# A change to a kernel

A Trainium2 kernel in raw Bass. Each change is traced through the code before it is run; then its result is given, and at the end why.

## The inputs

From the reference program:

~~~python
kernel_name = 'mk_conv_preact_d4_conv_nchw64_r2_196aa5'
~~~

The reference program's inputs, by name, type and shape:

~~~text
x: float32 [4, 32, 64, 64]
L0_conv_W: float32 [1, 1, 9216, 16]
L0_conv_pw: float32 [16, 32, 1, 1]
L0_conv_pb: float32 [16]
L0_conv_cw: float32 [16, 16, 3, 3]
L0_conv_cb: float32 [16]
L1_conv_weights: float32 [32, 32, 9]
L1_conv_tap_offsets: float32 [9, 2]
L2_conv_gk1: float32 [4, 16, 32, 4, 4]
L2_conv_gk2: float32 [4, 1, 16, 1, 1]
L2_conv_w1: float32 [4, 32, 32, 3, 3]
L2_conv_b1: float32 [4, 32]
L2_conv_gamma1: float32 [4, 32]
L2_conv_beta1: float32 [4, 32]
L2_conv_w2: float32 [4, 32, 32, 3, 3]
L2_conv_b2: float32 [4, 32]
L2_conv_gamma2: float32 [4, 32]
L2_conv_beta2: float32 [4, 32]
L3_conv_w1: float32 [10, 32, 32, 3, 3]
L3_conv_w2: float32 [10, 32, 32, 3, 3]
L3_conv_alpha: float32 [10]
L3_conv_bn1_gamma: float32 [32]
L3_conv_bn1_beta: float32 [32]
L3_conv_bn1_mean: float32 [32]
L3_conv_bn1_var: float32 [32]
L3_conv_bn2_gamma: float32 [32]
L3_conv_bn2_beta: float32 [32]
L3_conv_bn2_mean: float32 [32]
L3_conv_bn2_var: float32 [32]
~~~

## The kernel

This version passes the check below. Parts that the changes do not touch are left out, as marked.

~~~python
from contextlib import ExitStack
import concourse.bass as bass
from concourse import mybir
F32 = mybir.dt.float32
F32R = mybir.dt.float32r
ALU = mybir.AluOpType
ACT = mybir.ActivationFunctionType
AX = mybir.AxisListType
B, C, H, W = 4, 32, 64, 64
P = B * C
PIX = H * W
E0 = 16
NE = 4
NM = 10
TAPS = 9
PW = W + 2
PH = 68
CH = 512
NCH = PIX // CH
CR = CH // W
EPS = 1e-5
SPAN = 2 * PW + 2
S0 = CH + SPAN - 2
TAIL = H * PW - NCH * CH
R1 = 2 * CR + 3
CROWS = 8
REP = H - CROWS + 1
QI = CROWS + 2
NPIX = B * PIX
PB, CB, B1, G1, BE1, B2, G2, BE2 = 0, 1, 2, 3, 4, 5, 9, 13
N1G, N1B, N1M, N1V, N2G, N2B, N2M, N2V, AL, DY, DX = 17, 18, 19, 20, 21, 22, 23, 24, 25, 35, 44
NPAR = 53
def build(nc, x, w0, pw, cw, w1, w2a, w2b, w3a, w3b, par, out):
    ctx = ExitStack()
    with ctx:
        cursor = [nc.sbuf_base]
        def sb(name, shape, dt=F32, at=None):
            size = 4
            for n in shape[1:]:
                size *= n
            size = -(-size // 32) * 32
            if at is None:
                at = -(-cursor[0] // 32) * 32
                cursor[0] = at + size
            return nc.alloc_sbuf_tensor_at(name, shape, dt, offset=at), at, at + size
        def sem(name):
            return ctx.enter_context(nc.semaphore(name))
        X = sb("X", [P, PIX])[0]
        U = sb("U", [P, PIX])[0]
        IMG = sb("IMG", [P, PH * PW])[0]
        PAR = sb("PAR", [P, NPAR])[0]
        ST = sb("ST", [P, NCH, 6])[0]
        MV = sb("MV", [P, 2])[0]
        VE = sb("VE", [P, 1])[0]
        RS = sb("RS", [P, 1])[0]
        NMR = sb("NMR", [P, 1])[0]
        MHALF = sb("MHALF", [P, 4])[0]
        WE = sb("WE", [P, 4, C])[0]
        W1R = sb("W1R", [P, C, TAPS])[0]
        CO = sb("CO", [P, 4, TAPS])[0]
        CX = sb("CX", [P, TAPS])[0]
        XG = sb("XG", [P, 1])[0]
        CT = sb("CT", [P, TAPS])[0]
        WT = sb("WT", [P, C, TAPS])[0]
        W2A = sb("W2A", [96, 3, NE * C])[0]
        W2B = sb("W2B", [96, NE, 3, C])[0]
        W3A = sb("W3A", [96, 3 * C])[0]
        W3B = sb("W3B", [96, 3 * C])[0]
        AVG = sb("AVG", [P, B, C])[0]
        CI = sb("CI", [P, 7 * PW + 4])[0]
        ID = sb("ID", [P, P])[0]
# ... lines 72 to 74 left out
        LO = sb("LO", [P, PH * PW], F32R)[0]
        P1 = sb("P1", [P, PH * PW])[0]
        HS = [sb(f"HS{i}", [P, B, S0], F32R)[0] for i in range(2)]
        LS = [sb(f"LS{i}", [P, B, S0], F32R)[0] for i in range(2)]
        WA = sb("WA", [P, 3, CH], F32R)[0]
        WB = sb("WB", [96, 3, CH], F32R)[0]
        WC = sb("WC", [P, 2, CH], F32R)[0]
        RA, ra_at, _ = sb("RA", [P, 3, CH])
        RC = sb("RC", [P, 2, CH])[0]
        PWB = sb("PWB", [P, 2, B, E0])[0]
        CWB = sb("CWB", [P, 6, B, E0])[0]
        PARA = sb("PARA", [P, 5, CH])[0]
        PT = sb("PT", [P, 4 * CH + 64], at=ra_at)[0]
        PROD = [sb(f"PROD{i}", [P, CH])[0] for i in range(2)]
        RED = [sb(f"RED{i}", [P, P])[0] for i in range(2)]
        WR3 = sb("WR3", [96, NM, 3 * C])[0]
        WR3B = sb("WR3B", [96, NM, 3 * C])[0]
# ... lines 92 to 94 left out
        SK = [sb(f"SK{i}", [P, B, R1 * PW])[0] for i in range(2)]
        H1 = sb("H1", [P, B * QI * PW + 4])[0]
        SH = sb("SH", [P, NE, B * QI * PW])[0]
        CS = sb("CS", [96, B, 7 * PW])[0]
        Z = sb("Z", [P, NE, CH])[0]
        T2 = [sb(f"T2{i}", [P, CH])[0] for i in range(4)]
        IMG2 = sb("IMG2", [P, PH * PW])[0]
# ... lines 102 to 104 left out
        Q2 = sb("Q2", [P, 8, NE])[0]
        NA = sb("NA", [P, NE, 3])[0]
        AS = sb("AS", [P, 3])[0]
        OT = [sb(f"OT{i}", [P, CH])[0] for i in range(4)]
        assert cursor[0] <= hi_end
        ps = [ctx.enter_context(nc.psum_tensor(f"ps{i}", [P, CH], F32)) for i in range(8)]
        x_in = [sem(f"x_in{i}") for i in range(4)]
        w_pw, w_cw, w_main, w_par, w_l1, w_l2, w_l3 = (sem(f"w_{n}") for n in ("pw", "cw", "main", "par", "l1", "l2", "l3"))
        zeroed = sem("zeroed")
        wsplit = sem("wsplit")
        wl1_ready = sem("wl1_ready")
        wl3_ready = sem("wl3_ready")
# ... lines 117 to 119 left out
        rstd_ready = sem("rstd_ready")
        coef_ready = sem("coef_ready")
# ... lines 122 to 131 left out
        t_done = sem("t_done")
# ... lines 133 to 136 left out
        img_v = sem("img_v")
        img_a = sem("img_a")
        strip1 = [sem(f"strip1_{i}") for i in range(2)]
        c1_done = sem("c1_done")
        x2_done = sem("x2_done")
        ci_done = sem("ci_done")
        u2_done = sem("u2_done")
        cs_ready = sem("cs_ready")
        k1_done = sem("k1_done")
        sh1_ready = sem("sh1_ready")
        h1_done = sem("h1_done")
        sh_ready = sem("sh_ready")
        k2_done = sem("k2_done")
        bm_ready = sem("bm_ready")
        bm_done = sem("bm_done")
        sh2_ready = sem("sh2_ready")
        z_done = sem("z_done")
        as_ready = sem("as_ready")
        xa_done = sem("xa_done")
        strip3 = [sem(f"strip3_{i}") for i in range(2)]
        c3_done = sem("c3_done")
        g_done = sem("g_done")
        strip4 = [sem(f"strip4_{i}") for i in range(2)]
        c4_done = sem("c4_done")
        t4_done = sem("t4_done")
# ... lines 162 to 165 left out
        nmr_done = sem("nmr_done")
# ... lines 167 to 169 left out
        def rows(ap, r, n, c=1, w=W):
            return ap[:, r * PW:(r + n) * PW].rearrange("p (r c) -> p r c", c=PW)[:, :, c:c + w]
        block = ctx.enter_context(nc.Block())
        @block.sync
        def _(sp):
# ... lines 175 to 184 left out
            sp.dma_start(W2A[:, :, :], w2a).then_inc(w_l2, 16)
            sp.dma_start(W2B[:, :, :, :], w2b).then_inc(w_l2, 16)
# ... lines 187 to 190 left out
            def strip_block0(s, half, n):
                for b in range(B):
                    pb = slice(32 * b, 32 * b + 32)
                    hs, ls = HS[half], LS[half]
                    copies = [(hs, g, HI, g, n + 2 * PW) for g in range(3)] + [(hs, 3, LO, 0, n + 2 * PW)]
                    copies += [(ls, g, LO, off, n + 2 * PW if g < 2 else n) for g, off in enumerate((1, 2, PW + 1, PW + 2))]
                    for dst, g, src, off, m in copies:
                        sp.dma_start(dst[32 * g:32 * g + 32, b, 0:m].bitcast(F32),
                                     src[pb, bass.ds(s * CH + off, m)].bitcast(F32)).then_inc(strip0[half], 16)
# ... lines 200 to 209 left out
            def strips(stack, ready, img, groups, n_rows, need, free):
                for s in range(4):
                    need(s)
                    if s >= 2:
                        free(s)
                    for b in range(B):
                        for g in range(groups):
                            a = 2 * s * CR * PW + g
                            sp.dma_start(stack[s % 2][32 * g:32 * g + 32, b, 0:n_rows * PW], img[32 * b:32 * b + 32, a:a + n_rows * PW]).then_inc(ready[s % 2], 16)
            def need_img(base):
                def need(s):
                    last = min(2 * s + 2, NCH - 1)
                    sp.wait_ge(img_v, 4 * base + last // 2 + 1)
                    sp.wait_ge(img_a, 4 * base + (last + 1) // 2)
                return need
            strips(SK, strip1, IMG, 4, R1, need_img(0), lambda s: sp.wait_ge(c1_done, 2 * (s - 1)))
            sp.wait_ge(ci_done, 1)
            for b in range(B):
                for g in range(3):
                    sp.dma_start(CS[32 * g:32 * g + 32, b, :], CI[32 * b:32 * b + 32, g:g + 7 * PW]).then_inc(cs_ready, 16)
            sp.wait_ge(h1_done, 5)
            for e in range(NE):
                for g in range(3):
                    sp.dma_start(SH[32 * g:32 * g + 32, e, :], H1[32 * e:32 * e + 32, g:g + B * QI * PW]).then_inc(sh_ready, 16)
            strips(SK, strip3, IMG, 3, R1 - 1, need_img(1), lambda s: sp.wait_ge(c3_done, 2 * (s - 1)))
            def need4(s):
                sp.wait_ge(g_done, min(2 * s + 3, NCH))
                if s == 0:
                    sp.wait_ge(c3_done, NCH - 2)
                if s == 1:
                    sp.wait_ge(c3_done, NCH)
            strips(SK, strip4, IMG2, 3, R1 - 1, need4, lambda s: sp.wait_ge(c4_done, 2 * (s - 1)))
# ... lines 242 to 247 left out
        def _(gp):
            n = [0]
            def step(ins):
                n[0] += 1
                ins.then_inc(pstep, 1)
                gp.wait_ge(pstep, n[0])
# ... lines 254 to 264 left out
            gp.memset(CI[:, :], 0.0).then_inc(zeroed, 1)
            def rstd(k):
                gp.wait_ge(var_ready, k)
                gp.tensor_tensor(RS[:, :], VE[:, :], MHALF[:, 0:1], ALU.pow).then_inc(rstd_ready, 1)
            rstd(1)
# ... lines 270 to 302 left out
            gp.memset(MHALF[:, 1:2], 1.0).then_inc(wl1_ready, 1)
            gp.wait_ge(w_l3, 32)
            for raw, eff in ((WR3, W3A), (WR3B, W3B)):
                step(gp.tensor_scalar(eff[:, :], raw[:, 0, :], PAR[0:96, AL:AL + 1], None, ALU.mult))
                for e in range(1, NM):
                    step(gp.tensor_scalar(raw[:, e, :], raw[:, e, :], PAR[0:96, AL + e:AL + e + 1], None, ALU.mult))
                    step(gp.tensor_tensor(eff[:, :], eff[:, :], raw[:, e, :], ALU.add))
# ... lines 310 to 316 left out
            gp.memset(MHALF[:, 2:3], 1.0).then_inc(wl3_ready, 1)
            rstd(2)
            gp.memset(H1[:, :], 0.0).then_inc(zeroed, 1)
            gp.memset(IMG2[:, :], 0.0).then_inc(zeroed, 1)
            rstd(3)
            gp.wait_ge(bm_ready, 1)
            gp.tensor_tensor(Q2[:, 7, 1:2], Q2[:, 7, 0:1], MHALF[:, 0:1], ALU.pow).then_inc(bm_done, 1)
            gp.wait_ge(bm_ready, 4)
            for e in range(NE):
                ins = gp.tensor_tensor(Q2[:, 4, e:e + 1], Q2[:, 3, e:e + 1], MHALF[:, 0:1], ALU.pow)
            ins.then_inc(bm_done, 1)
# ... lines 328 to 334 left out
        def _(act):
# ... lines 336 to 366 left out
            def normalise(base):
                act.wait_ge(coef_ready, base + 1)
                for k in range(1, NCH, 2):
                    act.activation(rows(IMG, 1 + k * CR, CR), X[:, k * CH:(k + 1) * CH].rearrange("p (r c) -> p r c", c=W), ACT.Identity,
                                   bias=NMR[:, 0:1], scale=RS[:, 0:1]).then_inc(img_a, 1)
            normalise(0)
            act.wait_ge(coef_ready, 2)
            act.activation(U[:, :], X[:, :], ACT.Identity, bias=NMR[:, 0:1], scale=RS[:, 0:1]).then_inc(u2_done, 1)
            act.wait_ge(sh1_ready, 1)
            act.wait_ge(zeroed, 16)
            h4 = H1[:, 0:B * QI * PW].rearrange("p (b r c) -> p b r c", b=B, c=PW)
            for r in range(3):
                ins = act.activation(h4[:, :, 6 + r, 1:1 + W], h4[:, :, 6 + r, 1:1 + W], ACT.Relu, bias=Q2[:, 7, 3:4])
            ins.then_inc(h1_done, 1)
            for b in range(B):
                act.activation(h4[:, b, 1:6, 1:1 + W], ps[b][:, 0:5 * W].rearrange("p (r c) -> p r c", c=W), ACT.Relu,
                               bias=Q2[:, 7, 3:4], scale=Q2[:, 7, 2:3]).then_inc(h1_done, 1)
# ... lines 384 to 386 left out
            act.wait_ge(as_ready, 1)
            xin = X[:, 6 * W:(H - 1) * W].rearrange("p (r c) -> p r c", c=W)
            act.activation(xin[:, :, 1:W - 1], xin[:, :, 1:W - 1], ACT.Identity, bias=AS[:, 1:2]).then_inc(xa_done, 1)
            act.activation(xin[:, :, 0:1], xin[:, :, 0:1], ACT.Identity, bias=AS[:, 0:1]).then_inc(xa_done, 1)
            act.activation(xin[:, :, W - 1:W], xin[:, :, W - 1:W], ACT.Identity, bias=AS[:, 2:3]).then_inc(xa_done, 1)
            act.wait_ge(coef_ready, 3)
            for k in range(1, NCH, 2):
                act.activation(rows(IMG, 1 + k * CR, CR), X[:, k * CH:(k + 1) * CH].rearrange("p (r c) -> p r c", c=W), ACT.Identity,
                               bias=NMR[:, 0:1], scale=RS[:, 0:1]).then_inc(img_a, 1)
            act.wait_ge(wl3_ready, 1)
            for k in range(NCH):
# ... lines 398 to 404 left out
        def _(pe):
# ... lines 406 to 431 left out
            def tile(half, t, b):
                px = lambda s, off, k=P: s[half][0:k, b, off + t * P:off + (t + 1) * P]
                for dy in range(3):
                    pe.matmul(ps[b][:, :], px(HS, dy * PW), WA[:, dy, :], start=(dy == 0), stop=False)
                    pe.matmul(ps[b][:, :], px(HS, dy * PW, 96), WB[:, dy, :], start=False, stop=False)
                pe.matmul(ps[b][:, :], px(LS, 0), WC[:, 0, :], start=False, stop=False)
                pe.matmul(ps[b][:, :], px(LS, 2 * PW, 64), WC[0:64, 1, :], start=False, stop=True).then_inc(t_done, 1)
            def back(half, t, g, strip, first=False):
                pe.wait_ge(red_done, 4 * g + 4)
                if t == 0 and not first:
                    pe.wait_ge(d_done, strip - 1)
                pe.transpose(ps[4 + half][:, t * P:(t + 1) * P], RED[t % 2][:, :], ID[:, :]).then_inc(tr_done, 1)
# ... lines 444 to 466 left out
            def conv(stack, ready, wt, groups, slots, done, free):
                for s in range(4):
                    pe.wait_ge(ready[s % 2], 16 * B * groups * (s // 2 + 1))
                    for cc in range(2):
                        k = 2 * s + cc
                        if k >= 4:
                            free(k)
                        for y in range(slots):
                            for b in range(B):
                                ins = pe.matmul(ps[k % 4][32 * b:32 * b + 32, :], wt(y), rows(stack[s % 2][0:32 * groups, b, :], cc * CR + y, CR, 0),
                                                start=(y == 0), stop=(y == slots - 1))
                        ins.then_inc(done, 1)
            pe.wait_ge(wl1_ready, 1)
            conv(SK, strip1, lambda y: WE[:, y, :], 4, 4, c1_done, lambda k: pe.wait_ge(x2_done, k - 3))
            pe.wait_ge(w_l2, 32)
            pe.wait_ge(cs_ready, 16 * 12)
            pe.wait_ge(x2_done, NCH)
            for b in range(B):
                for dy in range(3):
                    ins = pe.matmul(ps[b][:, 0:5 * W], W2A[:, dy, :], rows(CS[:, b, :], dy, 5, 0), start=(dy == 0), stop=(dy == 2))
                ins.then_inc(k1_done, 1)
            pe.wait_ge(sh_ready, 16 * 12)
            for e in range(NE):
                for dy in range(3):
                    for b in range(B):
                        a = b * QI * PW
                        ins = pe.matmul(ps[e][32 * b:32 * b + 32, :], W2B[:, e, dy, :], rows(SH[0:96, e, a:a + QI * PW], dy, CROWS, 0),
# ... lines 494 to 499 left out
            pe.wait_ge(z_done, NE)
            conv(SK, strip3, lambda y: W3A[:, 32 * y:32 * y + 32], 3, 3, c3_done, lambda k: pe.wait_ge(g_done, k - 3))
            pe.wait_ge(g_done, NCH)
            conv(SK, strip4, lambda y: W3B[:, 32 * y:32 * y + 32], 3, 3, c4_done, lambda k: pe.wait_ge(t4_done, k - 3))
        @block.vector
        def _(ve):
            n = [0]
            def step(ins):
                n[0] += 1
                ins.then_inc(vstep, 1)
                ve.wait_ge(vstep, n[0])
            def coefs(k):
                step(ve.bn_aggr(MV[:, :], ST[:, :, :]))
                ve.tensor_scalar(VE[:, :], MV[:, 1:2], EPS, None, ALU.add).then_inc(var_ready, 1)
                ve.wait_ge(rstd_ready, k)
                ve.scalar_tensor_tensor(NMR[:, :], MV[:, 0:1], -1.0, RS[:, :], ALU.mult, ALU.mult).then_inc(nmr_done, 1)
# ... lines 516 to 535 left out
            def reduce(half, t, b, m):
                ve.wait_ge(mult_done, m + 1)
                ve.tensor_reduce(RED[t % 2][:, 32 * b:32 * b + 32], PROD[b % 2][:, :].rearrange("p (o e) -> p o e", e=E0), AX.X, ALU.add).then_inc(red_done, 1)
            def finish_chunk(k):
                ve.wait_ge(d_done, k + 2)
                xs = X[:, bass.ds(k * CH, CH)].rearrange("p (r c) -> p r c", c=W)
                d = P1[:, bass.ds(k * (CR * PW), CR * PW)].rearrange("p (r c) -> p r c", c=PW)[:, :, 0:W]
                ve.tensor_tensor(xs, d, xs, ALU.add).then_inc(x1_done, 1)
                ve.wait_ge(x1_done, k + 1)
                ve.bn_stats(ST[:, bass.ds(k, 1), :], xs).then_inc(st_done, 1)
            def product(t, b, m, pt):
                ve.wait_ge(t_done, m + 1)
                if not isinstance(m, int) or m >= 2:
                    ve.wait_ge(red_done, m - 1)
                ve.tensor_tensor(PROD[b % 2][:, :].rearrange("p (o e) -> p o e", e=E0), ps[b][:, :].rearrange("p (o e) -> p o e", e=E0),
                                 PT[:, pt].rearrange("p (a e) -> p a e", a=1).broadcast_to([P, C, E0]), ALU.mult).then_inc(mult_done, 1)
# ... lines 552 to 578 left out
            def normalise(k0):
                for k in range(0, NCH, 2):
                    ve.tensor_scalar(rows(IMG, 1 + k * CR, CR), X[:, k * CH:(k + 1) * CH].rearrange("p (r c) -> p r c", c=W),
                                     MV[:, 0:1], RS[:, 0:1], ALU.subtract, ALU.mult).then_inc(img_v, 1)
            coefs(2)
            ve.wait_ge(nmr_done, 2)
            ve.sem_inc(coef_ready, 1)
            normalise(0)
            for k in range(NCH):
                ve.wait_ge(c1_done, k + 1)
                xs = X[:, k * CH:(k + 1) * CH]
                ve.wait_ge(img_a, 4)
                ve.wait_ge(img_v, 4)
# ... lines 592 to 596 left out
            ve.wait_ge(nmr_done, 3)
            ve.sem_inc(coef_ready, 1)
            ve.tensor_scalar(rows(CI, 1, 4), X[:, 0:4 * W].rearrange("p (r c) -> p r c", c=W), MV[:, 0:1], RS[:, 0:1], ALU.subtract, ALU.mult).then_inc(ci_done, 1)
# ... lines 600 to 612 left out
            for e in range(NE):
# ... lines 614 to 644 left out
            ins.then_inc(as_ready, 1)
            ve.wait_ge(u2_done, 1)
            for r0, r1, z0 in ((0, 6, 0), (H - 1, H, 7 * W)):
                a, m = r0 * W, (r1 - r0) * W
                for e in range(NE):
                    step(ve.tensor_tensor(T2[e][:, 0:m], U[:, a:a + m], Z[:, e, z0:z0 + m], ALU.add))
                    step(ve.scalar_tensor_tensor(X[:, a:a + m], T2[e][:, 0:m], 0.0, X[:, a:a + m], ALU.max, ALU.add))
            ve.wait_ge(xa_done, 3)
            uin = U[:, 6 * W:(H - 1) * W].rearrange("p (r c) -> p r c", c=W)
            xin = X[:, 6 * W:(H - 1) * W].rearrange("p (r c) -> p r c", c=W)
            for e in range(NE):
                for j, (c0, c1) in enumerate(((0, 1), (1, W - 1), (W - 1, W))):
                    ins = ve.scalar_tensor_tensor(xin[:, :, c0:c1], uin[:, :, c0:c1], NA[:, e, j:j + 1], xin[:, :, c0:c1], ALU.max, ALU.add)
                step(ins)
            for k in range(NCH):
# ... lines 660 to 662 left out
            ve.wait_ge(nmr_done, 4)
            ve.sem_inc(coef_ready, 1)
            normalise(1)
# ... lines 666 to 671 left out
def kernel(**inputs):
# ... lines 673 to 676 left out
    col = lambda a: np.tile(a, P // a.size).reshape(P, 1)
    row = lambda a: np.broadcast_to(a.reshape(1, -1), (P, a.size))
    eo = lambda a: np.tile(a.T, (B, 1))
# ... lines 680 to 698 left out
    ins, args = {}, []
    for name, a in arrays.items():
        ins['in_' + name] = np.ascontiguousarray(a)
        args.append(nc.dram_tensor('in_' + name, a.shape, F32, kind="ExternalInput").ap())
    args.append(nc.dram_tensor("out_x", (P, PIX), F32, kind="ExternalOutput").ap())
# ... lines 704 to 707 left out
~~~

## The check

Each version is built for the chip and then run in the instruction-level simulator with its race detector on. The run must end, and the outputs must be finite and agree with the reference within bounds. A version can fail by a data race, a semaphore race, a deadlock, NaN or inf, wrong values, a read of memory that it has not written, or a refusal by the build. The simulator fills memory that was never written with NaN and refuses most reads of bytes that still belong to an earlier tile.

## Change 1, to the kernel above

~~~diff
--- before.py
+++ after.py
@@ -22,11 +22,19 @@
 SPAN = 2 * PW + 2
 S0 = CH + SPAN - 2
 TAIL = H * PW - NCH * CH
-R1 = 2 * CR + 3
 CROWS = 8
+PROWS = 14
 REP = H - CROWS + 1
 QI = CROWS + 2
+NIMG = PH * PW
 NPIX = B * PIX
+SHARE4_V = [(b, g) for b in range(B) for g in range(4)][:10]
+SHARE4_A = [(b, g) for b in range(B) for g in range(4)][10:]
+SHARE3_V = [(b, g) for b in range(B) for g in range(3)][:8]
+SHARE3_A = [(b, g) for b in range(B) for g in range(3)][8:]
+HALVES = ((6, 27), (27, H - 1 - PROWS))
+def span(g):
+    return max(g - 1, 0), max(1 - g, 0), W - abs(g - 1)
 PB, CB, B1, G1, BE1, B2, G2, BE2 = 0, 1, 2, 3, 4, 5, 9, 13
 N1G, N1B, N1M, N1V, N2G, N2B, N2M, N2V, AL, DY, DX = 17, 18, 19, 20, 21, 22, 23, 24, 25, 35, 44
 NPAR = 53
@@ -62,12 +70,11 @@
         XG = sb("XG", [P, 1])[0]
         CT = sb("CT", [P, TAPS])[0]
         WT = sb("WT", [P, C, TAPS])[0]
-        W2A = sb("W2A", [96, 3, NE * C])[0]
-        W2B = sb("W2B", [96, NE, 3, C])[0]
-        W3A = sb("W3A", [96, 3 * C])[0]
-        W3B = sb("W3B", [96, 3 * C])[0]
+        W2A = sb("W2A", [P, 3, NE * C])[0]
+        W2B = sb("W2B", [P, NE, 3, C])[0]
+        W3A = sb("W3A", [P, 3 * C])[0]
+        W3B = sb("W3B", [P, 3 * C])[0]
         AVG = sb("AVG", [P, B, C])[0]
-        CI = sb("CI", [P, 7 * PW + 4])[0]
         ID = sb("ID", [P, P])[0]
         S3 = sb("S3", [P, 8])[0]
         top = cursor[0]
@@ -92,12 +99,14 @@
         assert cursor[0] <= nc.sbuf_usable_end, (cursor[0], nc.sbuf_usable_end)
         hi_end = cursor[0]
         cursor[0] = top
-        SK = [sb(f"SK{i}", [P, B, R1 * PW])[0] for i in range(2)]
-        H1 = sb("H1", [P, B * QI * PW + 4])[0]
-        SH = sb("SH", [P, NE, B * QI * PW])[0]
-        CS = sb("CS", [96, B, 7 * PW])[0]
+        SKF = sb("SK", [P, B * NIMG])[0]
+        SK = SKF[:, :].rearrange("p (b n) -> p b n", b=B)
+        SH = SKF[:, 0:NE * B * QI * W].rearrange("p (e b n) -> p e b n", e=NE, b=B)
+        H1 = sb("H1", [P, B, CROWS * W])[0]
+        CS = sb("CS", [P, B, 7 * W])[0]
         Z = sb("Z", [P, NE, CH])[0]
         T2 = [sb(f"T2{i}", [P, CH])[0] for i in range(4)]
+        RR = [sb(f"RR{i}", [P, PROWS * (W - 2)])[0] for i in range(2)]
         IMG2 = sb("IMG2", [P, PH * PW])[0]
         S1 = sb("S1", [P, 5, 6])[0]
         S2 = sb("S2", [P, NE, 3, 6])[0]
@@ -136,39 +145,55 @@
         x1_done = sem("x1_done")
         img_v = sem("img_v")
         img_a = sem("img_a")
-        strip1 = [sem(f"strip1_{i}") for i in range(2)]
+        sk_pads = sem("sk_pads")
+        e1_v = sem("e1_v")
+        e1_a = sem("e1_a")
+        part1 = [sem(f"part1_{i}") for i in range(2)]
         c1_done = sem("c1_done")
         x2_done = sem("x2_done")
-        ci_done = sem("ci_done")
         u2_done = sem("u2_done")
-        cs_ready = sem("cs_ready")
         k1_done = sem("k1_done")
         sh1_ready = sem("sh1_ready")
-        h1_done = sem("h1_done")
-        sh_ready = sem("sh_ready")
         k2_done = sem("k2_done")
         bm_ready = sem("bm_ready")
         bm_done = sem("bm_done")
         sh2_ready = sem("sh2_ready")
         z_done = sem("z_done")
-        as_ready = sem("as_ready")
-        xa_done = sem("xa_done")
-        strip3 = [sem(f"strip3_{i}") for i in range(2)]
+        e3_v = sem("e3_v")
+        e3_a = sem("e3_a")
+        part3 = [sem(f"part3_{i}") for i in range(2)]
         c3_done = sem("c3_done")
         g_done = sem("g_done")
-        strip4 = [sem(f"strip4_{i}") for i in range(2)]
+        part4 = [sem(f"part4_{i}") for i in range(3)]
+        cs_v = sem("cs_v")
+        cs_a = sem("cs_a")
+        h1_v = sem("h1_v")
+        h1_a = sem("h1_a")
+        sh_v = sem("sh_v")
+        sh_a = sem("sh_a")
+        t2_done = sem("t2_done")
+        rr_done = sem("rr_done")
+        rp_done = sem("rp_done")
+        xs_done = sem("xs_done")
+        xh_done = sem("xh_done")
+        na_ready = sem("na_ready")
+        edge_done = sem("edge_done")
         c4_done = sem("c4_done")
         t4_done = sem("t4_done")
         r4_done = sem("r4_done")
         o_done = sem("o_done")
         x3_done = sem("x3_done")
         out_done = [sem(f"out_done{i}") for i in range(4)]
-        nmr_done = sem("nmr_done")
         st_done = sem("st_done")
         sh_avg = sem("sh_avg")
         d_done = sem("d_done")
         def rows(ap, r, n, c=1, w=W):
             return ap[:, r * PW:(r + n) * PW].rearrange("p (r c) -> p r c", c=PW)[:, :, c:c + w]
+        def hidden_copy(e, g):
+            pixel0, col0, width = span(g)
+            src = H1[32 * e:32 * e + 32, :, :].rearrange("p b (r c) -> p b r c", c=W)[:, :, :, pixel0:pixel0 + width]
+            dst = SH[32 * g:32 * g + 32, e, :, W:(1 + CROWS) * W].rearrange("p b (r c) -> p b r c", c=W)[:, :, :, col0:col0 + width]
+            return dst, src
         block = ctx.enter_context(nc.Block())
         @block.sync
         def _(sp):
@@ -182,8 +207,8 @@
                 sp.dma_start(RC[32 * g:32 * g + 32, 0, :], w0[tap, :, :]).then_inc(w_main, 16)
             for g, tap in enumerate((7, 8)):
                 sp.dma_start(RC[32 * g:32 * g + 32, 1, :], w0[tap, :, :]).then_inc(w_main, 16)
-            sp.dma_start(W2A[:, :, :], w2a).then_inc(w_l2, 16)
-            sp.dma_start(W2B[:, :, :, :], w2b).then_inc(w_l2, 16)
+            sp.dma_start(W2A[0:96, :, :], w2a).then_inc(w_l2, 16)
+            sp.dma_start(W2B[0:96, :, :, :], w2b).then_inc(w_l2, 16)
             sp.dma_start(WR3[:, :, :], w3a).then_inc(w_l3, 16)
             sp.dma_start(WR3B[:, :, :], w3b).then_inc(w_l3, 16)
             for g in range(4):
@@ -207,38 +232,27 @@
                     strip_block0(2 * it + half, half, CH)
             sp.wait_ge(t_done, 16 * 7)
             strip_block0(NCH, 0, TAIL)
-            def strips(stack, ready, img, groups, n_rows, need, free):
-                for s in range(4):
-                    need(s)
-                    if s >= 2:
-                        free(s)
-                    for b in range(B):
-                        for g in range(groups):
-                            a = 2 * s * CR * PW + g
-                            sp.dma_start(stack[s % 2][32 * g:32 * g + 32, b, 0:n_rows * PW], img[32 * b:32 * b + 32, a:a + n_rows * PW]).then_inc(ready[s % 2], 16)
-            def need_img(base):
-                def need(s):
-                    last = min(2 * s + 2, NCH - 1)
-                    sp.wait_ge(img_v, 4 * base + last // 2 + 1)
-                    sp.wait_ge(img_a, 4 * base + (last + 1) // 2)
-                return need
-            strips(SK, strip1, IMG, 4, R1, need_img(0), lambda s: sp.wait_ge(c1_done, 2 * (s - 1)))
-            sp.wait_ge(ci_done, 1)
-            for b in range(B):
-                for g in range(3):
-                    sp.dma_start(CS[32 * g:32 * g + 32, b, :], CI[32 * b:32 * b + 32, g:g + 7 * PW]).then_inc(cs_ready, 16)
-            sp.wait_ge(h1_done, 5)
-            for e in range(NE):
-                for g in range(3):
-                    sp.dma_start(SH[32 * g:32 * g + 32, e, :], H1[32 * e:32 * e + 32, g:g + B * QI * PW]).then_inc(sh_ready, 16)
-            strips(SK, strip3, IMG, 3, R1 - 1, need_img(1), lambda s: sp.wait_ge(c3_done, 2 * (s - 1)))
-            def need4(s):
-                sp.wait_ge(g_done, min(2 * s + 3, NCH))
-                if s == 0:
-                    sp.wait_ge(c3_done, NCH - 2)
-                if s == 1:
-                    sp.wait_ge(c3_done, NCH)
-            strips(SK, strip4, IMG2, 3, R1 - 1, need4, lambda s: sp.wait_ge(c4_done, 2 * (s - 1)))
+            def copy_rows(img, groups, r0, r1, ready):
+                n = (r1 - r0 - 1) * PW + W
+                for b in range(B):
+                    for g in range(groups):
+                        a = r0 * PW
+                        sp.dma_start(SK[32 * g:32 * g + 32, b, a:a + n], img[32 * b:32 * b + 32, a + g:a + g + n]).then_inc(ready, 16)
+            sp.wait_ge(img_v, 2)
+            sp.wait_ge(img_a, 2)
+            copy_rows(IMG, 4, 19, 43, part1[0])
+            sp.wait_ge(img_v, 3)
+            sp.wait_ge(img_a, 3)
+            copy_rows(IMG, 4, 43, 67, part1[1])
+            sp.wait_ge(img_v, 5)
+            sp.wait_ge(img_a, 5)
+            copy_rows(IMG, 3, 18, 42, part3[0])
+            sp.wait_ge(img_v, 6)
+            sp.wait_ge(img_a, 6)
+            copy_rows(IMG, 3, 42, 66, part3[1])
+            for i, (r0, r1, k) in enumerate(((0, 18, 3), (18, 42, 6), (42, 66, 8))):
+                sp.wait_ge(g_done, k)
+                copy_rows(IMG2, 3, r0, r1, part4[i])
             for k in range(NCH):
                 sp.wait_ge(o_done, k + 1)
                 sp.dma_start(out[:, k * CH:(k + 1) * CH], OT[k % 4][:, :]).then_inc(out_done[k % 4], 16)
@@ -262,10 +276,13 @@
             step(gp.memset(ID[:, :], 0.0))
             step(gp.affine_select(out=ID[:, :], in_=ID[:, :], compare_op=ALU.not_equal, fill=1.0, base=0,
                                   pattern=[[-1, P]], channel_multiplier=1))
-            gp.memset(CI[:, :], 0.0).then_inc(zeroed, 1)
+            for w in (W2A[96:128, :, :], W2B[96:128, :, :, :], W3A[96:128, :], W3B[96:128, :]):
+                gp.memset(w, 0.0).then_inc(zeroed, 1)
+            gp.wait_ge(zeroed, 17)
             def rstd(k):
                 gp.wait_ge(var_ready, k)
                 gp.tensor_tensor(RS[:, :], VE[:, :], MHALF[:, 0:1], ALU.pow).then_inc(rstd_ready, 1)
+                gp.wait_ge(rstd_ready, k)
             rstd(1)
             for k in range(NCH):
                 gp.wait_ge(hi_done, k + 1)
@@ -300,13 +317,13 @@
                 for k in range(1, TAPS):
                     ins = gp.tensor_tensor(WT[:, :, 0] if k < TAPS - 1 else WE[:, y, :], WT[:, :, 0], WT[:, :, k], ALU.add)
                     step(ins)
-            gp.memset(MHALF[:, 1:2], 1.0).then_inc(wl1_ready, 1)
+            gp.memset(CT[:, :], 0.0).then_inc(wl1_ready, 1)
             gp.wait_ge(w_l3, 32)
-            for raw, eff in ((WR3, W3A), (WR3B, W3B)):
-                step(gp.tensor_scalar(eff[:, :], raw[:, 0, :], PAR[0:96, AL:AL + 1], None, ALU.mult))
+            for raw, eff in ((WR3, W3A[0:96, :]), (WR3B, W3B[0:96, :])):
+                step(gp.tensor_scalar(eff, raw[:, 0, :], PAR[0:96, AL:AL + 1], None, ALU.mult))
                 for e in range(1, NM):
                     step(gp.tensor_scalar(raw[:, e, :], raw[:, e, :], PAR[0:96, AL + e:AL + e + 1], None, ALU.mult))
-                    step(gp.tensor_tensor(eff[:, :], eff[:, :], raw[:, e, :], ALU.add))
+                    step(gp.tensor_tensor(eff, eff, raw[:, e, :], ALU.add))
             for i, (g, be, m, v) in enumerate(((N1G, N1B, N1M, N1V), (N2G, N2B, N2M, N2V))):
                 sc, sh = S3[:, 2 * i:2 * i + 1], S3[:, 2 * i + 1:2 * i + 2]
                 step(gp.tensor_scalar(sc, PAR[:, v:v + 1], 1.0, EPS, ALU.mult, ALU.add))
@@ -314,17 +331,47 @@
                 step(gp.tensor_tensor(sc, sc, PAR[:, g:g + 1], ALU.mult))
                 step(gp.tensor_tensor(sh, PAR[:, m:m + 1], sc, ALU.mult))
                 step(gp.tensor_tensor(sh, PAR[:, be:be + 1], sh, ALU.subtract))
-            gp.memset(MHALF[:, 2:3], 1.0).then_inc(wl3_ready, 1)
+            gp.memset(CT[:, :], 0.0).then_inc(wl3_ready, 1)
+            def clear_pads(last):
+                gp.memset(SK[:, :, 0:PW], 0.0).then_inc(sk_pads, 1)
+                sk = SK[:, :, PW:19 * PW].rearrange("p b (r c) -> p b r c", c=PW)
+                gp.memset(sk[:, :, :, 0:1], 0.0).then_inc(sk_pads, 1)
+                gp.memset(sk[:, :, :, W - last:W], 0.0).then_inc(sk_pads, 1)
+            gp.wait_ge(t_done, 132)
+            clear_pads(2)
             rstd(2)
-            gp.memset(H1[:, :], 0.0).then_inc(zeroed, 1)
-            gp.memset(IMG2[:, :], 0.0).then_inc(zeroed, 1)
+            for m in (CS[:, :, :], IMG2[:, :]):
+                gp.memset(m, 0.0).then_inc(zeroed, 1)
+            gp.wait_ge(c1_done, NCH)
+            for e in range(NE):
+                gp.memset(SH[:, e, :, 0:W], 0.0).then_inc(zeroed, 1)
             rstd(3)
+            sh = SH[:, :, :, :].rearrange("p e b (r c) -> p (e b) r c", c=W)
+            gp.memset(SH[96:128, :, :, :], 0.0).then_inc(zeroed, 1)
+            gp.wait_ge(zeroed, 24)
+            gp.memset(sh[0:96, :, QI - 1, :], 0.0).then_inc(zeroed, 1)
+            gp.wait_ge(zeroed, 25)
+            gp.memset(sh[0:96, :, :, 0], 0.0).then_inc(zeroed, 1)
+            gp.wait_ge(zeroed, 26)
+            gp.memset(sh[0:96, :, :, W - 1], 0.0).then_inc(zeroed, 1)
+            gp.wait_ge(zeroed, 27)
             gp.wait_ge(bm_ready, 1)
             gp.tensor_tensor(Q2[:, 7, 1:2], Q2[:, 7, 0:1], MHALF[:, 0:1], ALU.pow).then_inc(bm_done, 1)
             gp.wait_ge(bm_ready, 4)
-            for e in range(NE):
-                ins = gp.tensor_tensor(Q2[:, 4, e:e + 1], Q2[:, 3, e:e + 1], MHALF[:, 0:1], ALU.pow)
-            ins.then_inc(bm_done, 1)
+            gp.tensor_tensor(Q2[:, 4, :], Q2[:, 3, :], MHALF[:, :], ALU.pow).then_inc(bm_done, 1)
+            gp.wait_ge(k2_done, NE)
+            clear_pads(1)
+            gp.wait_ge(u2_done, 1)
+            for e in range(NE):
+                gp.wait_ge(z_done, e + 1)
+                gp.tensor_tensor(T2[e][:, 0:6 * W], U[:, 0:6 * W], Z[:, e, 0:6 * W], ALU.add)
+                gp.tensor_tensor(T2[e][:, 6 * W:7 * W], U[:, (H - 1) * W:PIX], Z[:, e, 7 * W:8 * W], ALU.add).then_inc(t2_done, 1)
+            xp = X[:, (H - 1 - PROWS) * W:(H - 1) * W].rearrange("p (r c) -> p r c", c=W)[:, :, 1:W - 1]
+            for e in range(NE):
+                gp.wait_ge(rr_done, e + 1)
+                if e:
+                    gp.wait_ge(rp_done, e)
+                gp.tensor_tensor(xp, xp, RR[e % 2][:, :].rearrange("p (r c) -> p r c", c=W - 2), ALU.add).then_inc(rp_done, 1)
             rstd(4)
             for k in range(NCH):
                 gp.wait_ge(r4_done, k + 1)
@@ -364,36 +411,60 @@
                     act.activation(P1[:, bass.ds(it * 2 * CH + half * CH, CH)], ps[4 + half][:, :], ACT.Copy).then_inc(d_done, 1)
             act.wait_ge(tr_done, 33)
             act.activation(P1[:, NCH * CH:NCH * CH + TAIL], ps[4][:, 0:TAIL], ACT.Copy).then_inc(d_done, 1)
-            def normalise(base):
-                act.wait_ge(coef_ready, base + 1)
-                for k in range(1, NCH, 2):
-                    act.activation(rows(IMG, 1 + k * CR, CR), X[:, k * CH:(k + 1) * CH].rearrange("p (r c) -> p r c", c=W), ACT.Identity,
-                                   bias=NMR[:, 0:1], scale=RS[:, 0:1]).then_inc(img_a, 1)
-            normalise(0)
+            def norm(out_ap, k0, k1, p=slice(0, P), c0=0, c1=W):
+                return act.activation(out_ap, X[p, k0 * W:k1 * W].rearrange("p (r c) -> p r c", c=W)[:, :, c0:c1], ACT.Identity,
+                                      bias=NMR[p, 0:1], scale=RS[p, 0:1])
+            def image_and_stack(base, groups, first_rows, share, own):
+                act.wait_ge(coef_ready, base)
+                for k in (3, 5):
+                    norm(rows(IMG, 1 + k * CR, CR), k * CR, (k + 1) * CR).then_inc(img_a, 1)
+                act.wait_ge(sk_pads, 3 if groups == 4 else 6)
+                for n, (r0, r1) in enumerate(((0, first_rows), (first_rows, first_rows + CR))):
+                    for b, g in share:
+                        pixel0, col0, width = span(g)
+                        ins = norm(SK[32 * g:32 * g + 32, b, (1 + r0) * PW:(1 + r1) * PW].rearrange("p (r c) -> p r c", c=PW)[:, :, col0:col0 + width],
+                                   r0, r1, slice(32 * b, 32 * b + 32), pixel0, pixel0 + width)
+                    ins.then_inc(own, 1)
+                    if n == 0:
+                        norm(rows(IMG, 1 + 7 * CR, CR), 7 * CR, 8 * CR).then_inc(img_a, 1)
+            image_and_stack(1, 4, CR + 2, SHARE4_A, e1_a)
             act.wait_ge(coef_ready, 2)
+            act.wait_ge(zeroed, 19)
+            for b, g in SHARE3_A:
+                pixel0, col0, width = span(g)
+                ins = norm(CS[32 * g:32 * g + 32, b, W:5 * W].rearrange("p (r c) -> p r c", c=W)[:, :, col0:col0 + width],
+                           0, 4, slice(32 * b, 32 * b + 32), pixel0, pixel0 + width)
+            ins.then_inc(cs_a, 1)
             act.activation(U[:, :], X[:, :], ACT.Identity, bias=NMR[:, 0:1], scale=RS[:, 0:1]).then_inc(u2_done, 1)
             act.wait_ge(sh1_ready, 1)
-            act.wait_ge(zeroed, 16)
-            h4 = H1[:, 0:B * QI * PW].rearrange("p (b r c) -> p b r c", b=B, c=PW)
-            for r in range(3):
-                ins = act.activation(h4[:, :, 6 + r, 1:1 + W], h4[:, :, 6 + r, 1:1 + W], ACT.Relu, bias=Q2[:, 7, 3:4])
-            ins.then_inc(h1_done, 1)
-            for b in range(B):
-                act.activation(h4[:, b, 1:6, 1:1 + W], ps[b][:, 0:5 * W].rearrange("p (r c) -> p r c", c=W), ACT.Relu,
-                               bias=Q2[:, 7, 3:4], scale=Q2[:, 7, 2:3]).then_inc(h1_done, 1)
+            for b in (1, 3):
+                act.activation(H1[:, b, 0:5 * W], ps[b][:, 0:5 * W], ACT.Relu, bias=Q2[:, 7, 3:4], scale=Q2[:, 7, 2:3]).then_inc(h1_a, 1)
+            act.wait_ge(h1_v, 3)
+            act.wait_ge(h1_a, 2)
+            act.wait_ge(zeroed, 27)
+            for e in range(NE):
+                act.activation(*hidden_copy(e, 0), ACT.Copy).then_inc(sh_a, 1)
             act.wait_ge(sh2_ready, 1)
             for e in range(NE):
                 act.activation(Z[:, e, :], ps[e][:, :], ACT.Identity, bias=Q2[:, 6, e:e + 1], scale=Q2[:, 5, e:e + 1]).then_inc(z_done, 1)
-            act.wait_ge(as_ready, 1)
-            xin = X[:, 6 * W:(H - 1) * W].rearrange("p (r c) -> p r c", c=W)
-            act.activation(xin[:, :, 1:W - 1], xin[:, :, 1:W - 1], ACT.Identity, bias=AS[:, 1:2]).then_inc(xa_done, 1)
-            act.activation(xin[:, :, 0:1], xin[:, :, 0:1], ACT.Identity, bias=AS[:, 0:1]).then_inc(xa_done, 1)
-            act.activation(xin[:, :, W - 1:W], xin[:, :, W - 1:W], ACT.Identity, bias=AS[:, 2:3]).then_inc(xa_done, 1)
-            act.wait_ge(coef_ready, 3)
-            for k in range(1, NCH, 2):
-                act.activation(rows(IMG, 1 + k * CR, CR), X[:, k * CH:(k + 1) * CH].rearrange("p (r c) -> p r c", c=W), ACT.Identity,
-                               bias=NMR[:, 0:1], scale=RS[:, 0:1]).then_inc(img_a, 1)
+            act.wait_ge(na_ready, 1)
+            up = U[:, (H - 1 - PROWS) * W:(H - 1) * W].rearrange("p (r c) -> p r c", c=W)[:, :, 1:W - 1]
+            for e in range(NE):
+                if e >= 2:
+                    act.wait_ge(rp_done, e - 1)
+                act.activation(RR[e % 2][:, :].rearrange("p (r c) -> p r c", c=W - 2), up, ACT.Relu, bias=Z[:, e, 6 * W + 1:6 * W + 2]).then_inc(rr_done, 1)
+                if e == 1:
+                    act.wait_ge(edge_done, 1)
+                    xe = X[:, 6 * W:(H - 1) * W].rearrange("p (r c) -> p r c", c=W)
+                    act.activation(xe[:, :, 0:1], xe[:, :, 0:1], ACT.Identity, bias=AS[:, 0:1]).then_inc(xs_done, 1)
+                    act.activation(xe[:, :, W - 1:W], xe[:, :, W - 1:W], ACT.Identity, bias=AS[:, 2:3]).then_inc(xs_done, 1)
+            for i, (r0, r1) in enumerate(HALVES):
+                act.wait_ge(xh_done, i + 1)
+                xh = X[:, r0 * W:r1 * W].rearrange("p (r c) -> p r c", c=W)[:, :, 1:W - 1]
+                act.activation(xh, xh, ACT.Identity, bias=AS[:, 1:2]).then_inc(xs_done, 1)
+            image_and_stack(3, 3, CR + 1, SHARE3_A, e3_a)
             act.wait_ge(wl3_ready, 1)
+            act.wait_ge(zeroed, 19)
             for k in range(NCH):
                 act.wait_ge(c3_done, k + 1)
                 act.activation(rows(IMG2, 1 + k * CR, CR), ps[k % 4][:, :].rearrange("p (r c) -> p r c", c=W), ACT.Relu,
@@ -464,43 +535,57 @@
                 tile(0, 0, b)
             back(1, 3, 31, 7)
             back(0, 0, 32, 8)
-            def conv(stack, ready, wt, groups, slots, done, free):
-                for s in range(4):
-                    pe.wait_ge(ready[s % 2], 16 * B * groups * (s // 2 + 1))
-                    for cc in range(2):
-                        k = 2 * s + cc
-                        if k >= 4:
-                            free(k)
-                        for y in range(slots):
-                            for b in range(B):
-                                ins = pe.matmul(ps[k % 4][32 * b:32 * b + 32, :], wt(y), rows(stack[s % 2][0:32 * groups, b, :], cc * CR + y, CR, 0),
-                                                start=(y == 0), stop=(y == slots - 1))
-                        ins.then_inc(done, 1)
+            def conv(k, wt, slots, done):
+                for y in range(slots):
+                    for b in range(B):
+                        ins = pe.matmul(ps[k % 4][32 * b:32 * b + 32, :], wt(y), rows(SK[:, b, :], k * CR + y, CR, 0),
+                                        start=(y == 0), stop=(y == slots - 1))
+                ins.then_inc(done, 1)
+            def engine_rows(k, ev, ea):
+                if k < 2:
+                    pe.wait_ge(ev, k + 1)
+                    pe.wait_ge(ea, k + 1)
             pe.wait_ge(wl1_ready, 1)
-            conv(SK, strip1, lambda y: WE[:, y, :], 4, 4, c1_done, lambda k: pe.wait_ge(x2_done, k - 3))
+            for k in range(NCH):
+                engine_rows(k, e1_v, e1_a)
+                if k in (2, 5):
+                    pe.wait_ge(part1[k // 5], 16 * 16)
+                if k >= 4:
+                    pe.wait_ge(x2_done, k - 3)
+                conv(k, lambda y: WE[:, y, :], 4, c1_done)
             pe.wait_ge(w_l2, 32)
-            pe.wait_ge(cs_ready, 16 * 12)
-            pe.wait_ge(x2_done, NCH)
+            pe.wait_ge(cs_v, 1)
+            pe.wait_ge(cs_a, 1)
             for b in range(B):
                 for dy in range(3):
-                    ins = pe.matmul(ps[b][:, 0:5 * W], W2A[:, dy, :], rows(CS[:, b, :], dy, 5, 0), start=(dy == 0), stop=(dy == 2))
+                    ins = pe.matmul(ps[b][:, 0:5 * W], W2A[:, dy, :], CS[:, b, dy * W:(dy + 5) * W], start=(dy == 0), stop=(dy == 2))
                 ins.then_inc(k1_done, 1)
-            pe.wait_ge(sh_ready, 16 * 12)
-            for e in range(NE):
+            for e in range(NE):
+                pe.wait_ge(sh_v, 2 * e + 2)
+                pe.wait_ge(sh_a, e + 1)
                 for dy in range(3):
                     for b in range(B):
-                        a = b * QI * PW
-                        ins = pe.matmul(ps[e][32 * b:32 * b + 32, :], W2B[:, e, dy, :], rows(SH[0:96, e, a:a + QI * PW], dy, CROWS, 0),
+                        ins = pe.matmul(ps[e][32 * b:32 * b + 32, :], W2B[:, e, dy, :], SH[:, e, b, dy * W:(dy + CROWS) * W],
                                         start=(dy == 0), stop=(dy == 2))
                 ins.then_inc(k2_done, 1)
             for i, q in ((0, 0), (1, 2)):
                 pe.wait_ge(bm_ready, 2 + i)
                 pe.matmul(ps[4][:, 8 * i:8 * i + NE], AVG[:, :, :], Q2[:, q, :], start=True, stop=True).then_inc(sh_avg, 1)
             pe.wait_ge(wl3_ready, 1)
-            pe.wait_ge(z_done, NE)
-            conv(SK, strip3, lambda y: W3A[:, 32 * y:32 * y + 32], 3, 3, c3_done, lambda k: pe.wait_ge(g_done, k - 3))
-            pe.wait_ge(g_done, NCH)
-            conv(SK, strip4, lambda y: W3B[:, 32 * y:32 * y + 32], 3, 3, c4_done, lambda k: pe.wait_ge(t4_done, k - 3))
+            for k in range(NCH):
+                engine_rows(k, e3_v, e3_a)
+                if k in (2, 5):
+                    pe.wait_ge(part3[k // 5], 16 * 12)
+                if k >= 4:
+                    pe.wait_ge(g_done, k - 3)
+                conv(k, lambda y: W3A[:, 32 * y:32 * y + 32], 3, c3_done)
+            for k in range(NCH):
+                if k in (0, 2, 5):
+                    pe.wait_ge(part4[(k + 1) // 3], 16 * 12)
+                pe.wait_ge(g_done, min(5 + k, NCH))
+                if k >= 4:
+                    pe.wait_ge(t4_done, k - 3)
+                conv(k, lambda y: W3B[:, 32 * y:32 * y + 32], 3, c4_done)
         @block.vector
         def _(ve):
             n = [0]
@@ -512,7 +597,9 @@
                 step(ve.bn_aggr(MV[:, :], ST[:, :, :]))
                 ve.tensor_scalar(VE[:, :], MV[:, 1:2], EPS, None, ALU.add).then_inc(var_ready, 1)
                 ve.wait_ge(rstd_ready, k)
-                ve.scalar_tensor_tensor(NMR[:, :], MV[:, 0:1], -1.0, RS[:, :], ALU.mult, ALU.mult).then_inc(nmr_done, 1)
+                ins = ve.scalar_tensor_tensor(NMR[:, :], MV[:, 0:1], -1.0, RS[:, :], ALU.mult, ALU.mult)
+                if k > 1:
+                    ins.then_inc(coef_ready, 1)
             for k in range(NCH):
                 if k % 2 == 0:
                     ve.wait_ge(x_in[k // 2], 16)
@@ -576,27 +663,42 @@
             finish_chunk(6)
             finish_chunk(7)
             ve.wait_ge(st_done, NCH)
-            def normalise(k0):
-                for k in range(0, NCH, 2):
-                    ve.tensor_scalar(rows(IMG, 1 + k * CR, CR), X[:, k * CH:(k + 1) * CH].rearrange("p (r c) -> p r c", c=W),
-                                     MV[:, 0:1], RS[:, 0:1], ALU.subtract, ALU.mult).then_inc(img_v, 1)
+            def norm(out_ap, k0, k1, p=slice(0, P), c0=0, c1=W):
+                return ve.tensor_scalar(out_ap, X[p, k0 * W:k1 * W].rearrange("p (r c) -> p r c", c=W)[:, :, c0:c1],
+                                        MV[p, 0:1], RS[p, 0:1], ALU.subtract, ALU.mult)
+            def image_and_stack(groups, first_rows, share, own, whole):
+                for k in (2, 4):
+                    norm(rows(IMG, 1 + k * CR, CR), k * CR, (k + 1) * CR).then_inc(img_v, 1)
+                ve.wait_ge(sk_pads, 3 if groups == 4 else 6)
+                for n, (r0, r1) in enumerate(((0, first_rows), (first_rows, first_rows + CR))):
+                    for b, g in share:
+                        pixel0, col0, width = span(g)
+                        ins = norm(SK[32 * g:32 * g + 32, b, (1 + r0) * PW:(1 + r1) * PW].rearrange("p (r c) -> p r c", c=PW)[:, :, col0:col0 + width],
+                                   r0, r1, slice(32 * b, 32 * b + 32), pixel0, pixel0 + width)
+                    ins.then_inc(own, 1)
+                    if n == 0:
+                        norm(rows(IMG, 1 + 6 * CR, CR), 6 * CR, 7 * CR).then_inc(img_v, 1)
+                if whole:
+                    norm(rows(IMG, 1, 2 * CR), 0, 2 * CR).then_inc(img_v, 1)
             coefs(2)
-            ve.wait_ge(nmr_done, 2)
-            ve.sem_inc(coef_ready, 1)
-            normalise(0)
+            image_and_stack(4, CR + 2, SHARE4_V, e1_v, False)
             for k in range(NCH):
                 ve.wait_ge(c1_done, k + 1)
                 xs = X[:, k * CH:(k + 1) * CH]
-                ve.wait_ge(img_a, 4)
-                ve.wait_ge(img_v, 4)
+                if k == 0:
+                    ve.wait_ge(e1_v, 2)
+                    ve.wait_ge(e1_a, 2)
                 ve.tensor_tensor(xs, ps[k % 4][:, :], xs, ALU.add).then_inc(x2_done, 1)
                 ve.wait_ge(x2_done, k + 1)
                 ins = ve.bn_stats(ST[:, k, :], xs)
             step(ins)
             coefs(3)
-            ve.wait_ge(nmr_done, 3)
-            ve.sem_inc(coef_ready, 1)
-            ve.tensor_scalar(rows(CI, 1, 4), X[:, 0:4 * W].rearrange("p (r c) -> p r c", c=W), MV[:, 0:1], RS[:, 0:1], ALU.subtract, ALU.mult).then_inc(ci_done, 1)
+            ve.wait_ge(zeroed, 19)
+            for b, g in SHARE3_V:
+                pixel0, col0, width = span(g)
+                ins = norm(CS[32 * g:32 * g + 32, b, W:5 * W].rearrange("p (r c) -> p r c", c=W)[:, :, col0:col0 + width],
+                           0, 4, slice(32 * b, 32 * b + 32), pixel0, pixel0 + width)
+            ins.then_inc(cs_v, 1)
             step(ve.memset(S1[:, 4, :], 0.0))
             step(ve.memset(S1[:, 4, 0:6:3], (NPIX - B * 5 * W) / 2.0))
             for b in range(B):
@@ -610,6 +712,17 @@
             ve.wait_ge(bm_done, 1)
             step(ve.tensor_tensor(Q2[:, 7, 2:3], Q2[:, 7, 1:2], PAR[:, G1:G1 + 1], ALU.mult))
             ve.scalar_tensor_tensor(Q2[:, 7, 3:4], M2[:, 1, 1:2], Q2[:, 7, 2:3], PAR[:, BE1:BE1 + 1], ALU.mult, ALU.add).then_inc(sh1_ready, 1)
+            ve.wait_ge(sh1_ready, 1)
+            for b in (0, 2):
+                step(ve.tensor_scalar(H1[:, b, 0:5 * W], ps[b][:, 0:5 * W], Q2[:, 7, 2:3], Q2[:, 7, 3:4], ALU.mult, ALU.add))
+                ve.tensor_scalar(H1[:, b, 0:5 * W], H1[:, b, 0:5 * W], 0.0, None, ALU.max).then_inc(h1_v, 1)
+            ve.tensor_scalar(H1[:, :, 5 * W:CROWS * W], Q2[:, 7, 3:4].rearrange("p (a c) -> p a c", a=1).broadcast_to([P, B, 3 * W]), 0.0, None, ALU.max).then_inc(h1_v, 1)
+            ve.wait_ge(h1_v, 3)
+            ve.wait_ge(h1_a, 2)
+            ve.wait_ge(zeroed, 27)
+            for e in range(NE):
+                for g in (1, 2):
+                    ve.tensor_copy(*hidden_copy(e, g)).then_inc(sh_v, 1)
             for e in range(NE):
                 ve.wait_ge(k2_done, e + 1)
                 ve.bn_stats(S2[:, e, 0, :], ps[e][:, 0:6 * W])
@@ -642,27 +755,41 @@
             step(ins)
             for j in range(3):
                 ins = ve.tensor_reduce(AS[:, j:j + 1], NA[:, :, j], AX.X, ALU.add, negate=True)
-            ins.then_inc(as_ready, 1)
+            ins.then_inc(na_ready, 1)
             ve.wait_ge(u2_done, 1)
-            for r0, r1, z0 in ((0, 6, 0), (H - 1, H, 7 * W)):
-                a, m = r0 * W, (r1 - r0) * W
+            for j, c in ((0, 0), (2, W - 1)):
+                uc, xc = (m[:, 6 * W:(H - 1) * W].rearrange("p (r c) -> p r c", c=W)[:, :, c:c + 1] for m in (U, X))
                 for e in range(NE):
-                    step(ve.tensor_tensor(T2[e][:, 0:m], U[:, a:a + m], Z[:, e, z0:z0 + m], ALU.add))
-                    step(ve.scalar_tensor_tensor(X[:, a:a + m], T2[e][:, 0:m], 0.0, X[:, a:a + m], ALU.max, ALU.add))
-            ve.wait_ge(xa_done, 3)
-            uin = U[:, 6 * W:(H - 1) * W].rearrange("p (r c) -> p r c", c=W)
-            xin = X[:, 6 * W:(H - 1) * W].rearrange("p (r c) -> p r c", c=W)
-            for e in range(NE):
-                for j, (c0, c1) in enumerate(((0, 1), (1, W - 1), (W - 1, W))):
-                    ins = ve.scalar_tensor_tensor(xin[:, :, c0:c1], uin[:, :, c0:c1], NA[:, e, j:j + 1], xin[:, :, c0:c1], ALU.max, ALU.add)
-                step(ins)
-            for k in range(NCH):
+                    ins = ve.scalar_tensor_tensor(xc, uc, NA[:, e, j:j + 1], xc, ALU.max, ALU.add)
+                    if (j, e) == (2, NE - 1):
+                        ins.then_inc(edge_done, 1)
+                    else:
+                        step(ins)
+            for i, (r0, r1) in enumerate(HALVES):
+                uh, xh = (m[:, r0 * W:r1 * W].rearrange("p (r c) -> p r c", c=W)[:, :, 1:W - 1] for m in (U, X))
+                for e in range(NE):
+                    ins = ve.scalar_tensor_tensor(xh, uh, NA[:, e, 1:2], xh, ALU.max, ALU.add)
+                    if e < NE - 1:
+                        step(ins)
+                ins.then_inc(xh_done, 1)
+                if i == 0:
+                    for a, m, t0 in ((0, 6 * W, 0), ((H - 1) * W, W, 6 * W)):
+                        for e in range(NE):
+                            ve.wait_ge(t2_done, e + 1)
+                            step(ve.scalar_tensor_tensor(X[:, a:a + m], T2[e][:, t0:t0 + m], 0.0, X[:, a:a + m], ALU.max, ALU.add))
+                    ve.wait_ge(xs_done, 3)
+                    for k in range(0, 3):
+                        ve.bn_stats(ST[:, k, :], X[:, k * CH:(k + 1) * CH])
+            ve.wait_ge(rp_done, NE)
+            step(ve.bn_stats(ST[:, 7, :], X[:, 7 * CH:8 * CH]))
+            ve.wait_ge(xs_done, 4)
+            for k in range(3, 7):
                 ins = ve.bn_stats(ST[:, k, :], X[:, k * CH:(k + 1) * CH])
             step(ins)
             coefs(4)
-            ve.wait_ge(nmr_done, 4)
-            ve.sem_inc(coef_ready, 1)
-            normalise(1)
+            image_and_stack(3, CR + 1, SHARE3_V, e3_v, True)
+            ve.wait_ge(img_v, 7)
+            ve.wait_ge(img_a, 6)
             for k in range(NCH):
                 ve.wait_ge(c4_done, k + 1)
                 if k >= 4:
~~~

### Trace

1. Hunks in order.
   - Constants: PROWS=14, the share lists, HALVES=(6,27),(27,49), `span`.
   - W2A, W2B, W3A and W3B widen to 128 partitions. CI goes.
   - One full SK replaces the two strips, and SH aliases it. H1 and CS shrink, RR is new.
   - Semaphores are replaced and nmr_done is removed. `hidden_copy` is new.
   - sync: `copy_rows` in six groups.
   - gpsimd: weight zeros, `clear_pads`, SH zeros, a four-wide pow, T2, and the last interior rows of X.
   - scalar: stack shares, CS, H1, SH group 0, RR, X biases.
   - tensor: `conv` per chunk, K=128, new waits.
   - vector: coef_ready on the NMR instruction, stack shares, H1, SH groups 1 and 2, edges, halves, stats.

2. Space after `top`. SK is 4·68·66·4 = 71808 bytes, H1 8192, CS 7168, Z 8192, T2 8192, RR 6976, IMG2 17952: 128480 in all. The old sequence through IMG2 came to about 134.7 KB, so the region shrinks and the `hi_end` assert is easier to meet.

3. Does SK land on live block0 data? Its early writer is `clear_pads(2)` after `gp.wait_ge(t_done, 132)`, and 33 tile groups × 4 = 132. The strip buffers and their HI/LO sources are then finished. P1 can still be live for chunks 6 and 7. If lines 72 to 74 hold only HI, image b=2 starts on P1, and its pads reach byte 19·264 = 5016, while chunk 6 begins at byte 12672. Chunks 0 to 2 were read long before. Full writes into SK come after `coefs(2)`, hence after `finish_chunk(7)`. The placement depends partly on those unprinted lines.

4. Zero counts. The old wait of 16 covered CI, H1 and IMG2, leaving 13 earlier. Now 13+4=17, CS and IMG2 give 19, four SH rows 23, the SH quadrant 24, then 25, 26, 27. Every wait matches. The overlap of SH row 0 with `SH[96:128]` is separated by the rstd(3) completion wait.

5. Stage 1 rows. Chunk 0 reads stack rows 0..10: row 0 is cleared and the engines write 1..10. Chunk 1 reads 8..18, and the second part writes 11..18. Chunk 2 reads 16..26 and waits part1[0] (19..42, 16 DMAs = 256). Chunk 4 ends at 42. Chunk 5 begins at 40 and waits part1[1]; chunk 7 ends at 66. The pads for g=0 (column 0), g=2 (63) and g=3 (62, 63) match `clear_pads(2)`. The source image counts are img_v=2/img_a=2, then 3/3; rows 19..42 need pixel chunks 2 to 5, which are present.

6. Could vector overwrite X while scalar normalises it? At k=0, `ve.wait_ge(e1_a, 2)` follows every scalar read of X in that phase, chunk 7's norm included. It also covers RS and NMR before they are rewritten.

7. coef_ready: k=2 gives 1, k=3 gives 2, k=4 gives 3. Scalar waits 1, 2, 3, and the increment now rides on the NMR writer. All three agree.

8. PE drops `x2_done, NCH`. `cs_v` is raised after `coefs(3)`, which follows all x2 work, so banks 0..3 are drained. CS ends at 7·64, matching dy=2's slice. Quadrant 3 is zero in CS and in the weights.

9. Hidden copy. Vector drains banks 0 and 2, scalar 1 and 3, so no shared bank. h1_v reaches 3 and h1_a reaches 2. Both copy engines wait for these and for zeroed 27. K2 at e=0 waits sh_v 2 and sh_a 1; at e=3, 8 and 4. Writing ps[e] therefore follows all H1 drains. Row 9 and the side pads stay zero.

10. Four-wide pow reads `MHALF[:, :]`. The former writes of 1.0 to columns 1 and 2 now go to CT. Initialisation of columns 1..3 lies in unprinted lines; nothing printed shows it absent. CT's readers precede the memset through `step`.

11. X update. Edge columns, rows 6..62: vector, then scalar bias after edge_done. Interior rows 6..48: vector, then scalar after xh_done. Rows 49..62: RR on scalar, added by gpsimd with rp_done between passes. RR slot 0 at e=2 waits rp_done 1. The formulas agree: relu(u+z)=max(u,−z)+z. Edge columns and gpsimd's interior interleave but share no byte.

12. Could those waits lock? Scalar stops at e=1 for edge_done, which needs only na_ready work and u2_done, both earlier. Vector's xs_done 3 needs xh_done 1, already raised. rp_done 4 needs four RR writes, the third waiting only on rp_done 1. Progress is possible. Stats 0..2 use rows 0..23; 7 waits rp_done 4; 3..6 wait xs_done 4.

13. Scalar reads U, which it wrote itself. It has since waited h1_a 2, raised by later scalar activations; the Trainium skill's PSUM page calls the ScalarE queue strict FIFO. T2 waits u2_done and z_done.

14. Stage 3 stack. `clear_pads(1)` follows k2_done 4. Rows 1..9 and 10..17 come from engines, 18..41 and 42..65 from DMA. Quadrant 3 holds finite older values and meets zero weights. Does clearing row 18 race with the DMA at img_v 5? That count follows rstd(4), issued later on gpsimd. The Trainium skill's GPSIMD page has each core finish its share before starting the next instruction, and completion needs all eight, so rstd(4)'s completion includes the clear.

15. PE no longer waits z_done. e3_v follows vector's t2_done waits, which follow z_done 4, so the banks are free.

16. Stage 4. g_done 3 means conv3 chunks 0..2 are read; rows 0..17 are replaced while chunk 3 starts at 24. g_done 6: rows 18..41, while chunk 6 starts at 48. The last copy waits 8. Bank reuse at k=0 waits g_done 5, at k=3 waits 8. `whole` refreshes IMG rows 1..16 as img_v 7, awaited with img_a 6 before the tail.

17. Forecast: no printed line leads to a failure. The riskiest new accesses are the row 18 clear against part3[0], closed by rstd(4) completion behind img_v 5, and MHALF's unprinted columns. The interleaved X columns also depend on exact overlap tracking. A pass is expected.

Verdict before the run: it passes the check (chance of passing: 77 in 100).

### Result

The version passed the check.

## Why change 1 passed

A near version read memory that it had not written, or went out of bounds:

~~~text
RuntimeError: Attempt to read data for sbuf tensor SK_95 (id: 52) accessed memory that's potentially conflicting with
  - SH_96 (line 53, 
~~~

From that version to this one:

~~~diff
--- before.py
+++ after.py
@@ -100,6 +100,7 @@
         hi_end = cursor[0]
         cursor[0] = top
-        SK, sk_at, _ = sb("SK", [P, B, NIMG])
-        SH = sb("SH", [P, NE, B, QI * W], at=sk_at)[0]
+        SKF = sb("SK", [P, B * NIMG])[0]
+        SK = SKF[:, :].rearrange("p (b n) -> p b n", b=B)
+        SH = SKF[:, 0:NE * B * QI * W].rearrange("p (e b n) -> p e b n", e=NE, b=B)
         H1 = sb("H1", [P, B, CROWS * W])[0]
         CS = sb("CS", [P, B, 7 * W])[0]
~~~

The easiest place to break is the shared storage. Stage 3's `conv` reads `rows(SK[:, b, :], ...)` over all 128 partitions. Its three groups refresh only partitions 0 to 95, apart from the pads that `clear_pads(1)` clears. Partitions 96 to 127 otherwise keep stage 1's fourth group, or the zeros from `gp.memset(SH[96:128, :, :, :], 0.0)`. Both are finite, and the zeroed `W3A[96:128, :]` and `W3B[96:128, :]` cancel them.

That reuse is accepted because `SK` and `SH` are both views of `SKF`. The near version declared `SH` as a second tensor `at=sk_at`. Its message says a read of `SK_95` touched memory potentially conflicting with `SH_96`. The message does not name the instruction. Likely it is a stage 3 matmul reading bytes last written under the name `SH`. The rule, from the stated check and the message, is that the simulator refuses most reads of bytes that still belong to another tensor.

One name removes only that objection; the order comes from semaphores. `gp.wait_ge(c1_done, NCH)` precedes the first `SH` clear. `gp.wait_ge(k2_done, NE)` precedes `clear_pads(1)`. The part3 copies wait for `img_v` 5, which follows `rstd(4)`. The simulator pass does not itself settle chip behaviour.

The trace in hindsight. The forecast was right. One count in step 1 is false: `copy_rows` runs seven times, two for part1, two for part3 and three for part4, not in six groups. Nothing in the forecast rests on it. Step 14 came closest to deciding it: partitions 96 to 127 hold finite older values against zero weights, and `rstd(4)` closes the row 18 clear. Steps 4, 9 and 16 correctly close the zero counts, the bank drains and stage 4 reuse. The trace noted the `SK`/`SH` alias in step 1 but did not ask under which tensor's name the old bytes are read, which is what the near version got wrong. Step 3 rested on a guess about the left-out allocations, and step 10 on unprinted initialisation of `MHALF`. The pass shows that neither fails in the simulator.

To carry over. When two buffers are made to share space and a later full-partition read takes in bytes that one of them left behind, check that both are views of one tensor, that those bytes are finite under zero weights, and that semaphores order each change of use.
